# A change to a kernel

A Trainium2 kernel in raw Bass. Each change is traced through the code before it is run; then its result is given, and at the end why.

## The inputs

From the reference program:

~~~python
kernel_name = 'mk_adaln_ffn_d1_seqx_r4_6b18a5'
_drawn_inputs = setup_inputs
def setup_inputs(seed: int=0):
    np.random.seed(seed)
    _w = jnp.asarray
    def _rec_inputs():
        import jax
        import jax.numpy as jnp
        _rk = jax.random.key(seed)
        x = -0.000125 + 0.9999 * jax.random.normal(jax.random.fold_in(_rk, 1), (8, 256, 1024), jnp.float32)
        _lenS = 256 - jax.random.randint(jax.random.fold_in(_rk, 7), (8,), 0, max(1, 256 // 4) + 1, jnp.int32)
        _lenS2 = 256 - jax.random.randint(jax.random.fold_in(_rk, 8), (8,), 0, max(1, 256 // 4) + 1, jnp.int32)
        itok_B_3_7 = jax.random.randint(jax.random.fold_in(_rk, 11), (8,), 3, 8, jnp.int32)
        return (x, itok_B_3_7)
    x, itok_B_3_7 = _rec_inputs()
    def _L0_cond_setup():
        import jax, jax.numpy as jnp
        import numpy as np
        MAX_LORAS, OUT, IN = (8, 1024, 1024)
        B, S = (4, 512)
        key = jax.random.key(seed)
        k1, k2, k3 = jax.random.split(key, 3)
        x = jax.random.normal(k1, (B, S, IN), dtype=jnp.float32)
        weight = jax.random.normal(k2, (MAX_LORAS, OUT, IN), dtype=jnp.float32) * 0.02
        adapter_ids = jax.random.randint(k3, (B,), 0, MAX_LORAS, dtype=jnp.int32)
        return {'x': x, 'weight': weight, 'adapter_ids': adapter_ids}
    _L0_cond_all = _L0_cond_setup()
    _L0_cond_in = {k: v for k, v in _L0_cond_all.items() if k in ('weight',)}
    del _L0_cond_all
    def _L0_ffn_setup():
        import jax, jax.numpy as jnp
        import numpy as np
        NUM_EXPERTS = 4
        HIDDEN = 1024
        RANK = 8
        ALPHA = 8.0
        SCALE = ALPHA / RANK
        key = jax.random.key(seed)
        ks = jax.random.split(key, 6)
        B, T, H, E, R = (4, 1024, HIDDEN, NUM_EXPERTS, RANK)
        x = jax.random.normal(ks[0], (B, T, H), dtype=jnp.float32)
        W_up = jax.random.normal(ks[1], (H, H), dtype=jnp.float32) / np.sqrt(H)
        gate_w = jax.random.normal(ks[2], (E, H), dtype=jnp.float32) / np.sqrt(H)
        expert_bias = jnp.zeros((E,), dtype=jnp.float32)
        lora_A = jax.random.normal(ks[3], (E, R, H), dtype=jnp.float32) / np.sqrt(H)
        lora_B = jax.random.normal(ks[4], (E, H, R), dtype=jnp.float32) * 0.01
        return {'x': x, 'W_up': W_up, 'gate_w': gate_w, 'expert_bias': expert_bias, 'lora_A': lora_A, 'lora_B': lora_B}
    _L0_ffn_all = _L0_ffn_setup()
    _L0_ffn_in = {k: v for k, v in _L0_ffn_all.items() if k in ('W_up', 'gate_w', 'expert_bias', 'lora_A', 'lora_B')}
    del _L0_ffn_all
    return {'x': x, 'itok_B_3_7': itok_B_3_7, 'L0_cond_weight': _L0_cond_in['weight'], 'L0_ffn_W_up': _L0_ffn_in['W_up'], 'L0_ffn_gate_w': _L0_ffn_in['gate_w'], 'L0_ffn_expert_bias': _L0_ffn_in['expert_bias'], 'L0_ffn_lora_A': _L0_ffn_in['lora_A'], 'L0_ffn_lora_B': _L0_ffn_in['lora_B']}
def setup_inputs(seed=0):
    import zlib
    import numpy as np
    out = dict(_drawn_inputs(seed))
    spreads = {'L0_ffn_expert_bias': (0.0, 0.8)}
    factors = {'L0_ffn_gate_w': 4.311, 'L0_ffn_lora_A': 3.694, 'L0_ffn_lora_B': 3.695}
    for name, (base, spread) in spreads.items():
        noise = np.random.default_rng([zlib.crc32(name.encode()), seed]).standard_normal(out[name].shape)
        drawn = base * np.exp(spread * noise) if base else spread * noise
        out[name] = jnp.asarray(drawn.astype(out[name].dtype))
    for name, factor in factors.items():
        out[name] = (out[name] * factor).astype(out[name].dtype)
    return out
~~~

## The kernel

This version passes the check below.

~~~python
from contextlib import ExitStack
import concourse.bass as bass
from concourse import mybir
P = 128
F32 = mybir.dt.float32
F32R = mybir.dt.float32r
ALU = mybir.AluOpType
AX_X = mybir.AxisListType.X
A11, S1, A12, A22, S2, S3, S4 = range(7)
A21 = S1
B11, B21, B22, T1, T2, T3, T4 = range(7)
B12 = T4
def build(nc, xT, x, ids, w, w_up, gl, lora_b, bias, out):
    B, S, H = x.shape
    KC = H // P
    OC = H // P
    T = S // P
    A = w.shape[0] // OC
    E = bias.shape[1]
    ER = lora_b.shape[0]
    R = ER // E
    GL = ER + E
    Q = OC // 2
    HALF = H // 2
    RAWS = 7
    RING = 4
    AHEAD = 3
    HALVES = 2
    HK = KC // HALVES
    QUARTERS = 4
    QK = KC // QUARTERS
    XQ = 4
    XK = KC // XQ
    XD = 2
    XS = KC // XD
    UNITS = 8
    PLAIN = 2
    QUART = HALF // 2
    GATED = (B11, B21, T2, T3)
    GATES = ((B11, 0), (B21, 1), (T2, 1), (T3, 2))
    THIN = (B22, T1, T4)
    PARTS = 7
    SUMS = 5
    STEPS = 9
    WARM = 18
    BLOCKS = B * OC
    assert T == 2 and 4 * ER == P and HALF == 512 and B >= 4 and 2 * GL <= P
    def splits_at(b, c):
        n = b * OC + c + AHEAD
        if c < OC - AHEAD or (b == 1 and c == 5) or (b > PLAIN and c < OC - 1):
            return (n,) if n < BLOCKS else ()
        return ()
    def splits_after(b):
        done = [n for c in range(OC) for n in splits_at(b, c)]
        return range(done[-1] + 1, min((b + 1) * OC + AHEAD, BLOCKS))
    UNIT_AT = {(0, 5): 0, (0, 6): 1, (0, 7): 2}
    UNITS_AFTER = range(3, UNITS)
    parts_before = [4 * min(b, PLAIN) + PARTS * max(b - PLAIN, 0) for b in range(B + 1)]
    rows_before = [4 * min(b, PLAIN) + 11 * max(b - PLAIN, 0) for b in range(B + 1)]
    sums_before = [SUMS * max(b - PLAIN, 0) for b in range(B + 1)]
    gates_before = [2 * min(b, PLAIN) + 4 * max(b - PLAIN, 0) for b in range(B + 1)]
    products_before = [PARTS * max(b - PLAIN, 0) for b in range(B + 1)]
    with ExitStack() as ctx:
        spot = (nc.sbuf_base + 31) // 32 * 32
        def place(shape):
            nonlocal spot
            at, n = spot, 4
            for d in shape[1:]:
                n *= d
            spot += (n + 31) // 32 * 32
            assert spot <= nc.sbuf_top, (spot, nc.sbuf_top)
            return at
        def sb(name, shape, dt=F32):
            return nc.alloc_sbuf_tensor_at(name, shape, dt, offset=place(shape))
        def sb_over(first, second, shape):
            at = place(shape)
            return (nc.alloc_sbuf_tensor_at(first, shape, F32, offset=at),
                    nc.alloc_sbuf_tensor_at(second, shape, F32R, offset=at))
        w_raw, w_lo = sb_over("w_raw", "w_lo", [P, RAWS, KC * P])
        w_hi = sb("w_hi", [P, RING, KC * P], F32R)
        x_at = place([P, 2, KC, S])
        x_raw = nc.alloc_sbuf_tensor_at("x_raw", [P, 2, KC, S], F32, offset=x_at)
        x_hilo = nc.alloc_sbuf_tensor_at("x_hilo", [P, 2, KC, S], F32R, offset=x_at)
        wide_stage, wide_hi = sb_over("wide_stage", "wide_hi", [P, len(GATED), Q, HALF + GL])
        thin_stage, thin_hi = sb_over("thin_stage", "thin_hi", [P, len(THIN), Q, HALF])
        wide_raw, wide_lo = sb_over("wide_raw", "wide_lo", [P, len(GATED), Q, HALF + GL])
        thin_raw, thin_lo = sb_over("thin_raw", "thin_lo", [P, len(THIN), Q, HALF])
        y_at = place([P, PARTS, Q, 2, P])
        y_raw = nc.alloc_sbuf_tensor_at("y_raw", [P, PARTS, Q, 2, P], F32, offset=y_at)
        y_parts = nc.alloc_sbuf_tensor_at("y_parts", [P, PARTS, Q, 2, P], F32R, offset=y_at)
        y_slot = Q * 2 * P * 4
        gl_raw = nc.alloc_sbuf_tensor_at("gl_raw", [P, 3 * Q, GL], F32, offset=y_at + S2 * y_slot)
        lb_raw = nc.alloc_sbuf_tensor_at("lb_raw", [P, H], F32, offset=y_at + S3 * y_slot)
        warm_f = nc.alloc_sbuf_tensor_at("warm_f", [P, 2 * S], F32, offset=y_at + S4 * y_slot)
        warm = nc.alloc_sbuf_tensor_at("warm", [P, 2 * S], F32R, offset=y_at + S4 * y_slot)
        small = sb("small", [P, 2, S])
        rows = sb("rows", [P, T, H])
        lb_parts = sb("lb_parts", [P, H], F32R)
        bias_sb = sb("bias_sb", [P, E])
        rank = sb("rank", [P, E])
        eye_f, eye = sb_over("eye_f", "eye", [P, P])
        g_kept = sb("g_kept", [P, 2, GL])
        zg = sb("zg", [P, T, GL])
        lg = sb("lg", [P, T, E])
        lmax = sb("lmax", [P, T])
        top = sb("top", [P, T, E])
        score = sb("score", [P, T, E])
        smax = sb("smax", [P, T])
        pick = sb("pick", [P, T, E])
        zm = sb("zm", [P, T, ER])
        z_parts = sb("z_parts", [P, T, P], F32R)
        zT = sb("zT", [P, T, P], F32R)
        def bank(name):
            return ctx.enter_context(nc.psum_tensor(name, [P, 512], F32))
        ps_y = [bank(f"ps_y{i}") for i in range(2)]
        def banks(name):
            return ctx.enter_context(nc.psum_tensor(name, [P, 2, 512], F32))
        ps_u, ps_v, ps_p = (banks(f"ps_{n}") for n in ("u", "v", "p"))
        ps_plain = {(0, 0): ps_u, (0, 1): ps_p[:, 0, :], (1, 0): ps_v, (1, 1): ps_p[:, 1, :]}
        def out_cols(ps):
            return ps[:, :, 0:QUART]
        def gate_out(ps):
            return ps[:, 1, QUART:QUART + GL]
        def sem(name):
            return ctx.enter_context(nc.semaphore(name))
        x_raw_in = [sem(f"x_raw_in{d}") for d in range(XD)]
        w_raw_in = [sem(f"w_raw_in{s}") for s in range(RAWS)]
        up_raw_in = [sem(f"up_raw_in{u}") for u in range(UNITS)]
        stage_in = {q: sem(f"stage_in{q}") for q in (T1, T2, T3, T4)}
        rows_in = [sem(f"rows_in{t}") for t in range(T)]
        gl_in = sem("gl_in")
        lb_in = sem("lb_in")
        bias_in = sem("bias_in")
        warm_step = sem("warm_step")
        warm_ready = sem("warm_ready")
        x_hi_ready = sem("x_hi_ready")
        x_ready = sem("x_ready")
        w_hi_ready = sem("w_hi_ready")
        w_ready = sem("w_ready")
        block_done = sem("block_done")
        up_hi_ready = sem("up_hi_ready")
        up_ready = sem("up_ready")
        t_sum = sem("t_sum")
        t_hi_ready = sem("t_hi_ready")
        t_ready = sem("t_ready")
        gl_sum = sem("gl_sum")
        gl_hi_ready = sem("gl_hi_ready")
        gl_ready = sem("gl_ready")
        lb_hi_ready = sem("lb_hi_ready")
        lb_ready = sem("lb_ready")
        eye_step = sem("eye_step")
        eye_ready = sem("eye_ready")
        rank_ready = sem("rank_ready")
        y_small_ready = sem("y_small_ready")
        y_full_ready = sem("y_full_ready")
        y_sum = sem("y_sum")
        y_hi_ready = sem("y_hi_ready")
        y_ready = sem("y_ready")
        product_done = sem("product_done")
        g_step = sem("g_step")
        z_done = sem("z_done")
        z_step = sem("z_step")
        z_parts_ready = sem("z_parts_ready")
        zt_done = sem("zt_done")
        zt_ready = sem("zt_ready")
        out_done = sem("out_done")
        row_step = sem("row_step")
        stored = [sem(f"stored{t}") for t in range(T)]
        block = ctx.enter_context(nc.Block())
        def up_hi(q, ks, cols=slice(0, HALF)):
            return wide_hi[:, GATED.index(q), ks, cols] if q in GATED else thin_hi[:, THIN.index(q), ks, cols]
        def up_stage(q, ks):
            return (wide_stage[:, GATED.index(q), ks, 0:HALF] if q in GATED else thin_stage[:, THIN.index(q), ks, :])
        def up_lo(q, ks, cols=slice(0, HALF)):
            return wide_lo[:, GATED.index(q), ks, cols] if q in GATED else thin_lo[:, THIN.index(q), ks, cols]
        def up_raw(q, ks):
            return wide_raw[:, GATED.index(q), ks, 0:HALF] if q in GATED else thin_raw[:, THIN.index(q), ks, :]
        def gate_hi(q):
            return wide_hi[:, GATED.index(q), :, HALF:HALF + GL]
        def gate_lo(q):
            return wide_lo[:, GATED.index(q), :, HALF:HALF + GL]
        def quarter_of(u):
            r, j, h = u // 4, u // 2 % 2, u % 2
            return ((B11, B12), (B21, B22))[r][h], slice(2 * j, 2 * j + 2), (r, h, j)
        def pair(j):
            return slice(2 * j, 2 * j + 2)
        T_ORDER = (T3, T1, T2, T4)
        def t_count(q, j):
            return 2 * T_ORDER.index(q) + j + 1
        SUM_ORDER = (T3, T2, T1, T4)
        def t_sum_count(q, j):
            return 2 * SUM_ORDER.index(q) + j + 1
        @block.sync
        def _(sp):
            def adapter(b):
                i = sp.value_load(ids[0:1, b:b + 1])
                i = i + (i < 0) * A
                i = i * (i > -1)
                i = i + (i > A - 1) * (A - 1 - i)
                return sp.snap(i, min_val=0, max_val=A - 1)
            def load_w(n, i):
                if n >= RAWS:
                    sp.wait_ge(block_done, n - RAWS + 1)
                sp.dma_start(w_raw[:, n % RAWS, :], w[bass.ds(i * OC + n % OC, 1), :, :].rearrange("a p n -> (a p) n")
                             ).then_inc(w_raw_in[n % RAWS], 16)
            def load_x(b):
                sp.wait_ge(block_done, b * OC)
                for d in range(XD):
                    ks = slice(d * XS, (d + 1) * XS)
                    sp.dma_start(x_raw[:, 1, ks, :], xT[b, :, ks, :]).then_inc(x_raw_in[d], 16)
            def load_unit(u):
                q, ks, (r, h, j) = quarter_of(u)
                sp.dma_start(up_raw(q, ks), w_up[r, h, j, :, :].rearrange("p (i n) -> p i n", i=2)
                             ).then_inc(up_raw_in[u], 16)
            def load_stage(q, r, h):
                for j in range(2):
                    sp.dma_start(up_stage(q, pair(j)), w_up[r, h, j, :, :].rearrange("p (i n) -> p i n", i=2)
                                 ).then_inc(stage_in[q], 16)
            def load_rows(b):
                for t in range(T):
                    if b > 0:
                        sp.wait_ge(stored[t], b * 16)
                    sp.dma_start(rows[:, t, :], x[b, t * P:(t + 1) * P, :]).then_inc(rows_in[t], 16)
            def store_rows(b, t, n):
                sp.wait_ge(row_step, rows_before[b] + n)
                sp.dma_start(out[b, t * P:(t + 1) * P, :], rows[:, t, :]).then_inc(stored[t], 16)
            def store_part(b, t, j, n):
                sp.wait_ge(row_step, rows_before[b] + n)
                part = slice(j * HALF, (j + 1) * HALF)
                sp.dma_start(out[b, t * P:(t + 1) * P, part], rows[:, t, part]).then_inc(stored[t], 16)
            def store_batch(b):
                if b < PLAIN:
                    store_rows(b, 0, 2)
                    store_rows(b, 1, 4)
                else:
                    store_rows(b, 1, 10)
                    store_rows(b, 0, 11)
            def load_blocks(first, stop, i):
                for n in range(first, min(stop, BLOCKS)):
                    if n % OC == 0:
                        i = adapter(n // OC)
                    load_w(n, i)
                return i
            i = adapter(0)
            i = load_blocks(0, 4, i)
            for n in range(4, OC):
                load_unit(n - 4)
                i = load_blocks(n, n + 1, i)
            sp.dma_start(gl_raw[:, 0:2 * Q, :], gl[:, :, :]).then_inc(gl_in, 16)
            for u in range(4, UNITS):
                load_unit(u)
            for k in range(4):
                sp.dma_start(lb_raw[k * ER:(k + 1) * ER, :], lora_b[:, :]).then_inc(lb_in, 16)
            sp.dma_start(bias_sb[:, :], bias[:, :]).then_inc(bias_in, 16)
            i = load_blocks(OC, OC + RAWS - 1, i)
            load_x(1)
            i = load_blocks(OC + RAWS - 1, OC + RAWS, i)
            load_rows(0)
            load_stage(T3, 0, 1)
            load_stage(T1, 1, 1)
            load_stage(T2, 0, 0)
            for b in range(1, B):
                if b == PLAIN:
                    sp.wait_ge(out_done, PLAIN * 4)
                    load_stage(T4, 1, 0)
                store_batch(b - 1)
                first = b * OC + RAWS
                i = load_blocks(first, first + 3, i)
                load_rows(b)
                i = load_blocks(first + 3, first + OC - 1, i)
                if b + 1 < B:
                    load_x(b + 1)
                i = load_blocks(first + OC - 1, first + OC, i)
            store_rows(B - 1, 1, 10)
            store_part(B - 1, 0, 0, 10)
            store_part(B - 1, 0, 1, 11)
            sp.wait_ge(stored[0], (B + 1) * 16)
            sp.wait_ge(stored[1], B * 16)
        @block.gpsimd
        def _(pool):
            pool.memset(eye_f[:, :], 0.0).then_inc(eye_step, 1)
            pool.wait_ge(eye_step, 1)
            pool.affine_select(out=eye_f[:, :], in_=eye_f[:, :], compare_op=ALU.not_equal, fill=1.0,
                               base=0, pattern=[[-1, P]], channel_multiplier=1).then_inc(eye_step, 1)
            for e in range(E):
                pool.memset(rank[:, e:e + 1], float(E - e)).then_inc(rank_ready, 1)
            pool.wait_ge(gl_in, 16)
            pool.tensor_tensor(gl_raw[:, 2 * Q:3 * Q, :], gl_raw[:, Q:2 * Q, :], gl_raw[:, 0:Q, :], ALU.subtract
                               ).then_inc(gl_sum, 1)
        @block.scalar
        def _(act):
            def x_hi(b, q):
                act.wait_ge(x_raw_in[q * XD // XQ], (b + 1) * 16)
                ks = slice(q * XK, (q + 1) * XK)
                act.copy(x_hilo[:, 0, ks, :], x_raw[:, 1, ks, :]).then_inc(x_hi_ready, 1)
            def first_w_hi(q):
                act.wait_ge(w_raw_in[0], 16)
                part = slice(q * QK * P, (q + 1) * QK * P)
                act.copy(w_hi[:, 0, part], w_raw[:, 0, part]).then_inc(w_hi_ready, 1)
            def w_hi_part(n):
                if n >= RING:
                    act.wait_ge(block_done, n - RING + 1)
                act.wait_ge(w_raw_in[n % RAWS], (n // RAWS + 1) * 16)
                for h in range(HALVES):
                    part = slice(h * HK * P, (h + 1) * HK * P)
                    act.copy(w_hi[:, n % RING, part], w_raw[:, n % RAWS, part]
                             ).then_inc(w_hi_ready, QUARTERS // HALVES)
            def unit_hi(u):
                q, ks, _ = quarter_of(u)
                act.wait_ge(up_raw_in[u], 16)
                act.copy(up_hi(q, ks), up_raw(q, ks)).then_inc(up_hi_ready, 1)
            def t_hi(q):
                for j in range(2):
                    act.wait_ge(t_sum, t_sum_count(q, j))
                    act.copy(up_hi(q, pair(j)), up_raw(q, pair(j))).then_inc(t_hi_ready, 1)
            def y_small(b, c):
                act.wait_ge(block_done, b * OC + c + 1)
                act.copy(small[:, c % 2, :], ps_y[c % 2][:, S:2 * S]).then_inc(y_small_ready, 1)
            def y_hi_part(p):
                act.copy(y_parts[:, p, :, 0, :], y_raw[:, p, :, 1, :]).then_inc(y_hi_ready, 1)
            def z_back(b):
                for t in range(T):
                    act.wait_ge(zt_done, b * T + t + 1)
                    act.copy(zT[:, t, :], ps_y[t][:, 0:P]).then_inc(zt_ready, 1)
            def gate_high(n):
                q, m = GATES[n]
                act.copy(gate_hi(q), gl_raw[:, m * Q:(m + 1) * Q, :]).then_inc(gl_hi_ready, 1)
            def constants():
                act.wait_ge(gl_sum, 1)
                gate_high(2)
                gate_high(3)
                act.wait_ge(lb_in, 4 * 16)
                act.copy(lb_parts[:, :], lb_raw[:, :]).then_inc(lb_hi_ready, 1)
                act.wait_ge(eye_step, 2)
                act.copy(eye[:, :], eye_f[:, :]).then_inc(eye_ready, 1)
            def first_product(b):
                for c in range(OC):
                    y_small(b, c)
                    for n in splits_at(b, c):
                        w_hi_part(n)
                    if c == 4:
                        act.wait_ge(y_full_ready, b * OC + Q)
                        y_hi_part(A11)
                        if b < PLAIN:
                            y_hi_part(A21)
                    if c == 5 and b >= PLAIN:
                        act.wait_ge(y_sum, sums_before[b] + 1)
                        y_hi_part(S3)
                    if (b, c) in UNIT_AT:
                        unit_hi(UNIT_AT[b, c])
                    if (b, c) == (0, 5):
                        act.wait_ge(gl_in, 16)
                        gate_high(0)
                        gate_high(1)
                    if (b, c) == (1, 7):
                        t_hi(T3)
                    if (b, c) == (2, 3):
                        t_hi(T2)
                    if (b, c) == (2, 5):
                        t_hi(T4)
            def plain(b):
                if b == 0:
                    unit_hi(UNITS_AFTER[0])
                act.wait_ge(y_full_ready, (b + 1) * OC)
                y_hi_part(A12)
                y_hi_part(A22)
                if b == 0:
                    for u in UNITS_AFTER[1:]:
                        unit_hi(u)
                    constants()
                else:
                    t_hi(T1)
                for q in range(XQ):
                    x_hi(b + 1, q)
                w_hi_part(splits_after(b)[0])
                z_back(b)
                for n in splits_after(b)[1:]:
                    w_hi_part(n)
            def strassen(b):
                act.wait_ge(y_sum, sums_before[b] + 3)
                y_hi_part(S2)
                act.wait_ge(y_full_ready, (b + 1) * OC)
                y_hi_part(A12)
                act.wait_ge(y_sum, sums_before[b] + 5)
                y_hi_part(S1)
                y_hi_part(A22)
                y_hi_part(S4)
                if b + 1 < B:
                    for q in range(XQ):
                        x_hi(b + 1, q)
                z_back(b)
                for n in splits_after(b):
                    w_hi_part(n)
            for d in range(XD):
                ks = slice(d * XS, (d + 1) * XS)
                act.dma_start(x_raw[:, 1, ks, :], xT[0, :, ks, :]).then_inc(x_raw_in[d], 16)
            for q in range(XQ - 1):
                x_hi(0, q)
            for q in range(QUARTERS // 2):
                first_w_hi(q)
            x_hi(0, XQ - 1)
            for q in range(QUARTERS // 2, QUARTERS):
                first_w_hi(q)
            for n in range(1, AHEAD):
                w_hi_part(n)
            for b in range(B):
                first_product(b)
                if b < PLAIN:
                    plain(b)
                else:
                    strassen(b)
        @block.vector
        def _(dve):
            def x_lo(b, q):
                dve.wait_ge(x_hi_ready, b * XQ + q + 1)
                ks = slice(q * XK, (q + 1) * XK)
                dve.tensor_tensor(x_hilo[:, 1, ks, :], x_raw[:, 1, ks, :], x_hilo[:, 0, ks, :].bitcast(F32),
                                  ALU.subtract).then_inc(x_ready, 1)
            def first_w_lo(q):
                dve.wait_ge(w_hi_ready, q + 1)
                part = slice(q * QK * P, (q + 1) * QK * P)
                dve.tensor_tensor(w_lo[:, 0, part], w_raw[:, 0, part], w_hi[:, 0, part].bitcast(F32),
                                  ALU.subtract).then_inc(w_ready, 1)
            def w_lo_part(n):
                for h in range(HALVES):
                    dve.wait_ge(w_hi_ready, n * QUARTERS + (h + 1) * (QUARTERS // HALVES))
                    part = slice(h * HK * P, (h + 1) * HK * P)
                    dve.tensor_tensor(w_lo[:, n % RAWS, part], w_raw[:, n % RAWS, part],
                                      w_hi[:, n % RING, part].bitcast(F32), ALU.subtract
                                      ).then_inc(w_ready, QUARTERS // HALVES)
            def unit_lo(u):
                q, ks, _ = quarter_of(u)
                dve.wait_ge(up_hi_ready, u + 1)
                dve.tensor_tensor(up_lo(q, ks), up_raw(q, ks), up_hi(q, ks).bitcast(F32),
                                  ALU.subtract).then_inc(up_ready, 1)
            def t_raw(q, j):
                ks = pair(j)
                if q == T3:
                    dve.wait_ge(stage_in[T1], 32)
                    dve.wait_ge(stage_in[T3], 32)
                    ins = dve.tensor_tensor(up_raw(T3, ks), up_stage(T1, ks), up_stage(T3, ks),
                                            ALU.subtract)
                elif q == T2:
                    dve.wait_ge(stage_in[T2], 32)
                    dve.wait_ge(t_sum, t_sum_count(T3, j))
                    ins = dve.tensor_tensor(up_raw(T2, ks), up_raw(T3, ks), up_stage(T2, ks),
                                            ALU.add)
                elif q == T1:
                    dve.wait_ge(t_sum, t_sum_count(T2, j))
                    ins = dve.tensor_tensor(up_raw(T1, ks), up_stage(T1, ks), up_raw(T2, ks),
                                            ALU.subtract)
                else:
                    dve.wait_ge(stage_in[T4], 32)
                    ins = dve.tensor_tensor(up_raw(T4, ks), up_stage(T4, ks), up_raw(T2, ks),
                                            ALU.subtract)
                ins.then_inc(t_sum, 1)
            def t_lo(q, j):
                dve.wait_ge(t_hi_ready, t_count(q, j))
                dve.tensor_tensor(up_lo(q, pair(j)), up_raw(q, pair(j)),
                                  up_hi(q, pair(j)).bitcast(F32), ALU.subtract).then_inc(t_ready, 1)
            def gate_low(n):
                q, m = GATES[n]
                dve.wait_ge(gl_hi_ready, n + 1)
                dve.tensor_tensor(gate_lo(q), gl_raw[:, m * Q:(m + 1) * Q, :], gate_hi(q).bitcast(F32),
                                  ALU.subtract).then_inc(gl_ready, 1)
            def lora_b_lo():
                dve.wait_ge(lb_hi_ready, 1)
                dve.tensor_tensor(lb_parts[2 * ER:P, :], lb_raw[2 * ER:P, :], lb_parts[2 * ER:P, :].bitcast(F32),
                                  ALU.subtract).then_inc(lb_ready, 1)
            def y_full(b, c):
                p = A11 if c < Q else A12
                dve.wait_ge(y_small_ready, b * OC + c + 1)
                dve.tensor_tensor(y_raw[:, p:p + 2, c % Q, 1, :],
                                  ps_y[c % 2][:, 0:S].rearrange("p (t n) -> p t n", t=T),
                                  small[:, c % 2, :].rearrange("p (t n) -> p t n", t=T), ALU.add
                                  ).then_inc(y_full_ready, 1)
            def y_add(to, a, c, op, ks=slice(0, Q)):
                dve.tensor_tensor(y_raw[:, to, ks, 1, :], y_raw[:, a, ks, 1, :], y_raw[:, c, ks, 1, :], op
                                  ).then_inc(y_sum, 1)
            def y_lo_part(b, n, p):
                dve.wait_ge(y_hi_ready, parts_before[b] + n)
                dve.tensor_tensor(y_parts[:, p, :, 1, :], y_raw[:, p, :, 1, :], y_parts[:, p, :, 0, :].bitcast(F32),
                                  ALU.subtract).then_inc(y_ready, 1)
            def add_row(b, t, j, ps, after=0):
                part = slice(j * HALF, (j + 1) * HALF)
                if after:
                    dve.wait_ge(row_step, rows_before[b] + after)
                row = rows[:, t, part].rearrange("p (h n) -> p h n", h=2)
                dve.tensor_tensor(row, ps, row, ALU.add).then_inc(row_step, 1)
            def choose(b):
                def link(i, ins):
                    ins.then_inc(z_step, 1)
                    dve.wait_ge(z_step, b * (STEPS - 1) + i)
                if b == 0:
                    dve.wait_ge(bias_in, 16)
                    dve.wait_ge(rank_ready, E)
                wide = [P, T, E]
                link(1, dve.tensor_tensor(lg[:, :, :], zg[:, :, ER:GL], bias_sb[:, :].unsqueeze(1).to_broadcast(wide),
                                          ALU.add))
                link(2, dve.reduce_max(lmax[:, :], lg[:, :, :], AX_X))
                link(3, dve.tensor_tensor(top[:, :, :], lg[:, :, :], lmax[:, :].unsqueeze(2).to_broadcast(wide),
                                          ALU.is_ge))
                link(4, dve.tensor_tensor(score[:, :, :], top[:, :, :], rank[:, :].unsqueeze(1).to_broadcast(wide),
                                          ALU.mult))
                link(5, dve.reduce_max(smax[:, :], score[:, :, :], AX_X))
                link(6, dve.tensor_tensor(pick[:, :, :], score[:, :, :], smax[:, :].unsqueeze(2).to_broadcast(wide),
                                          ALU.is_equal))
                for t in range(T):
                    ins = dve.tensor_tensor(zm[:, t, :].rearrange("p (e r) -> p e r", r=R),
                                            zg[:, t, 0:ER].rearrange("p (e r) -> p e r", r=R),
                                            pick[:, t, :].unsqueeze(2).to_broadcast([P, E, R]), ALU.mult)
                link(7, ins)
                quads = z_parts[:, :, :].rearrange("p t (k j n) -> p t k j n", k=2, j=2)
                for t in range(T):
                    twice = zm[:, t, :].unsqueeze(1).to_broadcast([P, 2, ER])
                    ins = dve.tensor_copy(quads[:, t, :, 0, :], twice)
                link(8, ins)
                for t in range(T):
                    twice = zm[:, t, :].unsqueeze(1).to_broadcast([P, 2, ER])
                    dve.tensor_tensor(quads[:, t, :, 1, :], twice, quads[:, t, :, 0, :].bitcast(F32), ALU.subtract
                                      ).then_inc(z_parts_ready, 1)
            def first_product(b):
                for c in range(OC):
                    if c == OC - 1 and b >= PLAIN:
                        dve.wait_ge(y_full_ready, b * OC + c)
                        y_add(S2, A22, S3, ALU.subtract, slice(0, Q - 1))
                    y_full(b, c)
                    if c == 3 and b >= PLAIN:
                        dve.wait_ge(y_full_ready, b * OC + Q)
                        y_add(S3, A11, A21, ALU.subtract)
                        dve.wait_ge(y_sum, sums_before[b] + 1)
                    for n in splits_at(b, c):
                        w_lo_part(n)
                    if c == 4:
                        y_lo_part(b, 1, A11)
                        if b < PLAIN:
                            y_lo_part(b, 2, A21)
                    if (b, c) == (0, 6):
                        gate_low(0)
                        gate_low(1)
                    if (b, c) in UNIT_AT:
                        unit_lo(UNIT_AT[b, c])
                    if b == 1 and c >= 4:
                        t_raw((T3, T2)[(c - 4) // 2], c % 2)
                    if b == PLAIN and c in (2, 3):
                        t_raw(T4, c - 2)
                    if b == PLAIN and c in (4, 5):
                        if c == 4:
                            dve.wait_ge(t_sum, t_sum_count(T4, 1))
                        t_lo(T2, c - 4)
                    if b == PLAIN and c == 6:
                        t_lo(T4, 0)
            def plain(b):
                if b == 0:
                    unit_lo(UNITS_AFTER[0])
                y_lo_part(b, 3, A12)
                y_lo_part(b, 4, A22)
                if b == 0:
                    for u in UNITS_AFTER[1:]:
                        unit_lo(u)
                    gate_low(2)
                    gate_low(3)
                    lora_b_lo()
                else:
                    for j in range(2):
                        t_raw(T1, j)
                    for j in range(2):
                        t_lo(T3, j)
                    for j in range(2):
                        t_lo(T1, j)
                for q in range(XQ):
                    x_lo(b + 1, q)
                dve.wait_ge(z_done, b + 1)
                dve.tensor_copy(zg[:, 0, :], gate_out(ps_u)).then_inc(g_step, 1)
                dve.tensor_copy(zg[:, 1, :], gate_out(ps_v)).then_inc(g_step, 1)
                dve.wait_ge(g_step, gates_before[b] + 2)
                choose(b)
                for n in splits_after(b):
                    w_lo_part(n)
                for i, (t, j) in enumerate(((0, 0), (0, 1), (1, 0), (1, 1))):
                    dve.wait_ge(rows_in[t], (b + 1) * 16)
                    dve.wait_ge(out_done, b * 4 + i + 1)
                    add_row(b, t, j, out_cols(ps_plain[t, j]) if j == 0 else
                            ps_plain[t, j].rearrange("p (h n) -> p h n", h=2))
            def strassen(b):
                dve.wait_ge(y_full_ready, (b + 1) * OC)
                y_add(S2, A22, S3, ALU.subtract, slice(Q - 1, Q))
                dve.wait_ge(y_sum, sums_before[b] + 3)
                y_lo_part(b, 2, S3)
                y_add(S4, A12, S2, ALU.subtract)
                y_add(S1, A21, A22, ALU.add)
                dve.wait_ge(y_sum, sums_before[b] + 5)
                y_lo_part(b, 3, S2)
                dve.wait_ge(rows_in[0], (b + 1) * 16)
                dve.wait_ge(product_done, products_before[b] + 1)
                dve.tensor_copy(g_kept[:, 0, :], gate_out(ps_u)).then_inc(g_step, 1)
                add_row(b, 0, 0, out_cols(ps_u))
                y_lo_part(b, 4, A12)
                y_lo_part(b, 5, S1)
                y_lo_part(b, 6, A22)
                y_lo_part(b, 7, S4)
                dve.wait_ge(rows_in[1], (b + 1) * 16)
                dve.wait_ge(product_done, products_before[b] + 2)
                dve.tensor_copy(g_kept[:, 1, :], gate_out(ps_v)).then_inc(g_step, 1)
                add_row(b, 1, 1, out_cols(ps_v))
                add_row(b, 1, 0, out_cols(ps_v))
                if b == PLAIN:
                    t_lo(T4, 1)
                dve.wait_ge(product_done, products_before[b] + 3)
                dve.wait_ge(g_step, gates_before[b] + 2)
                dve.tensor_tensor(zg[:, 1, :], gate_out(ps_u), g_kept[:, 1, :], ALU.add).then_inc(g_step, 1)
                add_row(b, 1, 0, out_cols(ps_u), after=3)
                add_row(b, 1, 1, out_cols(ps_u), after=2)
                add_row(b, 0, 1, out_cols(ps_u))
                if b + 1 < B:
                    x_lo(b + 1, 0)
                dve.wait_ge(product_done, products_before[b] + 4)
                dve.tensor_tensor(zg[:, 0, :], gate_out(ps_p), g_kept[:, 0, :], ALU.add).then_inc(g_step, 1)
                dve.wait_ge(g_step, gates_before[b] + 4)
                choose(b)
                if b + 1 < B:
                    x_lo(b + 1, 1)
                dve.wait_ge(product_done, products_before[b] + 5)
                add_row(b, 1, 1, ps_u[:, 0, :].rearrange("p (h n) -> p h n", h=2), after=5)
                if b + 1 < B:
                    x_lo(b + 1, 2)
                    x_lo(b + 1, 3)
                for n in splits_after(b):
                    w_lo_part(n)
                lora_before = PLAIN * 4 + (b - PLAIN) * 4
                dve.wait_ge(out_done, lora_before + 1)
                add_row(b, 1, 1, ps_y[1][:, :].rearrange("p (h n) -> p h n", h=2), after=7)
                dve.wait_ge(out_done, lora_before + 2)
                add_row(b, 0, 0, out_cols(ps_p), after=1)
                dve.wait_ge(out_done, lora_before + 3)
                add_row(b, 1, 0, ps_v[:, 0, :].rearrange("p (h n) -> p h n", h=2), after=4)
                dve.wait_ge(out_done, lora_before + 4)
                dve.wait_ge(product_done, products_before[b] + 7)
                add_row(b, 0, 1, ps_u[:, 0, :].rearrange("p (h n) -> p h n", h=2), after=6)
            dve.memset(warm_f[:, :], 0.0).then_inc(warm_step, 1)
            dve.wait_ge(warm_step, 1)
            dve.tensor_copy(warm[:, :], warm_f[:, :]).then_inc(warm_ready, 1)
            for q in range(XQ - 1):
                x_lo(0, q)
            for q in range(QUARTERS // 2):
                first_w_lo(q)
            x_lo(0, XQ - 1)
            for q in range(QUARTERS // 2, QUARTERS):
                first_w_lo(q)
            for n in range(1, AHEAD):
                w_lo_part(n)
            for b in range(B):
                first_product(b)
                if b < PLAIN:
                    plain(b)
                else:
                    strassen(b)
        @block.tensor
        def _(pe):
            def warm_up():
                pe.wait_ge(warm_ready, 1)
                for _ in range(WARM):
                    pe.matmul(ps_y[0][:, :], warm[:, 0:P], warm[:, :], start=True, stop=True)
            def first_product(b):
                for c in range(OC):
                    n = b * OC + c
                    if n >= 2:
                        pe.wait_ge(y_full_ready, n - 1)
                    if c == 1 and b > PLAIN:
                        pe.wait_ge(row_step, rows_before[b] - 3)
                    for k in range(KC):
                        if n == 0 and k % QK == 0:
                            pe.wait_ge(w_ready, k // QK + 1)
                        elif k % HK == 0:
                            pe.wait_ge(w_ready, n * QUARTERS + (k // HK + 1) * (QUARTERS // HALVES))
                        if c == 0 and k % XK == 0:
                            pe.wait_ge(x_ready, b * XQ + k // XK + 1)
                        if k % 2 == 0:
                            for i in (k, k + 1):
                                pe.matmul(ps_y[c % 2][:, :], w_hi[:, n % RING, i * P:(i + 1) * P], x_hilo[:, :, i, :],
                                          start=(i == 0), stop=False)
                            for i in (k, k + 1):
                                last = pe.matmul(ps_y[c % 2][:, S:2 * S], w_lo[:, n % RAWS, i * P:(i + 1) * P],
                                                 x_hilo[:, 0, i, :], start=False, stop=(i == KC - 1))
                    last.then_inc(block_done, 1)
            def quarter_wide(ps, p, q, k, start, stop, gated):
                for n, (y, up) in enumerate(((0, up_hi), (0, up_lo), (1, up_hi))):
                    for h in range(2):
                        end = (h + 1) * QUART + (GL if h == 1 and gated else 0)
                        last = pe.matmul(ps[:, h, 0:end - h * QUART], y_parts[:, p, k, y, :],
                                         up(q, k, slice(h * QUART, end)), start=start and n == 0,
                                         stop=stop and n == 2, skip_group_check=True)
                return last
            def quarter(ps, p, q, k, start, stop):
                pe.matmul(ps, y_parts[:, p, k, 0, :], up_hi(q, k), start=start, stop=False,
                          skip_group_check=True)
                pe.matmul(ps, y_parts[:, p, k, 0, :], up_lo(q, k), start=False, stop=False,
                          skip_group_check=True)
                return pe.matmul(ps, y_parts[:, p, k, 1, :], up_hi(q, k), start=False, stop=stop,
                                 skip_group_check=True)
            def transpose_z(b):
                for t in range(T):
                    pe.wait_ge(z_parts_ready, b * T + t + 1)
                    pe.matmul(ps_y[t][:, 0:P], z_parts[:, t, :], eye[:, :], start=True, stop=True
                              ).then_inc(zt_done, 1)
            def add_lora(b, t, j, ps, start=False):
                pe.wait_ge(zt_ready, b * T + t + 1)
                pe.matmul(ps, zT[:, t, :], lb_parts[:, j * HALF:(j + 1) * HALF],
                          start=start, stop=True, skip_group_check=True).then_inc(out_done, 1)
            def add_lora_wide(b, t, j, ps):
                pe.wait_ge(zt_ready, b * T + t + 1)
                for h in range(2):
                    first = j * HALF + h * QUART
                    last = pe.matmul(ps[:, h, 0:QUART], zT[:, t, :], lb_parts[:, first:first + QUART],
                                     start=False, stop=True, skip_group_check=True)
                last.then_inc(out_done, 1)
            def plain(b):
                def term(t, j, c):
                    left = ((A11, A12), (A21, A22))[t][c // Q]
                    right = ((B11, B12), (B21, B22))[c // Q][j]
                    if j == 0:
                        return quarter_wide(ps_plain[t, j], left, right, c % Q, c == 0, False, True)
                    return quarter(ps_plain[t, j], left, right, c % Q, c == 0, False)
                if b == 0:
                    pe.wait_ge(gl_ready, 2)
                for c in range(OC):
                    if b == 0 and c % 2 == 0:
                        pe.wait_ge(up_ready, c + 2)
                    if c == 0:
                        pe.wait_ge(y_ready, parts_before[b] + 2)
                    if c == Q:
                        pe.wait_ge(y_ready, parts_before[b] + 4)
                    term(0, 1, c)
                    term(0, 0, c)
                    last = term(1, 0, c)
                last.then_inc(z_done, 1)
                if b == 0:
                    pe.wait_ge(eye_ready, 1)
                    pe.wait_ge(lb_ready, 1)
                for c in range(OC):
                    if c == Q + 2:
                        transpose_z(b)
                    term(1, 1, c)
                add_lora_wide(b, 0, 0, ps_plain[0, 0])
                add_lora(b, 0, 1, ps_plain[0, 1])
                add_lora_wide(b, 1, 0, ps_plain[1, 0])
                add_lora(b, 1, 1, ps_plain[1, 1])
            def product(b, n, ps, p, q, start):
                for k in range(Q):
                    last = quarter_wide(ps, p, q, k, start and k == 0, False, True)
                last.then_inc(product_done, 1)
            def product_thin(b, n, ps, p, q, start):
                for k in range(Q):
                    last = quarter(ps, p, q, k, start and k == 0, False)
                    if n == 6 and k == 1:
                        transpose_z(b)
                last.then_inc(product_done, 1)
            def strassen(b):
                y_before = parts_before[b]
                rows_done = rows_before[b]
                first = b == PLAIN
                if first:
                    pe.wait_ge(row_step, rows_done)
                    pe.wait_ge(gl_ready, len(GATES))
                pe.wait_ge(y_ready, y_before + 1)
                product(b, 1, ps_u, A11, B11, True)
                pe.wait_ge(y_ready, y_before + 2)
                if first:
                    pe.wait_ge(t_ready, t_count(T3, 1))
                product(b, 2, ps_v, S3, T3, True)
                pe.wait_ge(y_ready, y_before + 3)
                pe.wait_ge(row_step, rows_done + 1)
                if first:
                    pe.wait_ge(t_ready, t_count(T2, 1))
                product(b, 3, ps_u, S2, T2, False)
                pe.wait_ge(y_ready, y_before + 4)
                product(b, 4, ps_p, A12, B21, True)
                pe.wait_ge(y_ready, y_before + 5)
                pe.wait_ge(row_step, rows_done + 6)
                product_thin(b, 5, ps_u[:, 0, :], S1, T1, True)
                if first:
                    pe.wait_ge(t_ready, t_count(T4, 1))
                pe.wait_ge(row_step, rows_done + 3)
                pe.wait_ge(y_ready, y_before + 6)
                product_thin(b, 6, ps_v[:, 0, :], A22, T4, True)
                pe.wait_ge(zt_ready, b * T + 2)
                add_lora(b, 1, 1, ps_y[1][:, :], True)
                add_lora_wide(b, 0, 0, ps_p)
                add_lora(b, 1, 0, ps_v[:, 0, :])
                pe.wait_ge(row_step, rows_done + 7)
                add_lora(b, 0, 1, ps_u[:, 0, :])
                pe.wait_ge(y_ready, y_before + 7)
                product_thin(b, 7, ps_u[:, 0, :], S4, B22, False)
            warm_up()
            for b in range(B):
                first_product(b)
                if b < PLAIN:
                    plain(b)
                else:
                    strassen(b)
def kernel(x, itok_B_3_7, L0_cond_weight, L0_ffn_W_up, L0_ffn_gate_w, L0_ffn_expert_bias, L0_ffn_lora_A,
           L0_ffn_lora_B):
    import numpy as np
    import concourse.bacc as bacc
    from concourse.bass_utils import run_bass_kernel_spmd
    x, ids, w, w_up, gate_w, bias, lora_a, lora_b = (np.asarray(a) for a in (
        x, itok_B_3_7, L0_cond_weight, L0_ffn_W_up, L0_ffn_gate_w, L0_ffn_expert_bias, L0_ffn_lora_A,
        L0_ffn_lora_B))
    B, S, H = x.shape
    A = w.shape[0]
    E, R, _ = lora_a.shape
    C = H // P
    arrays = {
        "xT": x.reshape(B, S, C, P).transpose(0, 3, 2, 1),
        "x": x,
        "ids": ids.reshape(1, B),
        "w": w.reshape(A, C, P, C, P).transpose(0, 1, 4, 3, 2).reshape(A * C, P, H),
        "w_up": w_up.T.reshape(2, 2, 2, P, 2, H // 2).transpose(0, 4, 1, 3, 2, 5).reshape(2, 2, 2, P, H),
        "gl": np.concatenate([lora_a.reshape(E * R, H), gate_w]).T.reshape(C, P, E * R + E).transpose(1, 0, 2),
        "lora_b": lora_b.transpose(0, 2, 1).reshape(E * R, H),
        "bias": np.broadcast_to(bias, (P, E)),
    }
    arrays = {k: np.ascontiguousarray(a) for k, a in arrays.items()}
    nc = bacc.Bacc("TRN2", target_bir_lowering=False, num_devices=1, dynamic_dma_scratch_size=1024)
    args = {k: nc.dram_tensor(f"{k}_dram", a.shape, mybir.dt.from_np(a.dtype), kind="ExternalInput").ap()
            for k, a in arrays.items()}
    out = nc.dram_tensor("out_dram", x.shape, F32, kind="ExternalOutput").ap()
    build(nc, *args.values(), out)
    r = run_bass_kernel_spmd(nc, [{f"{k}_dram": a for k, a in arrays.items()}], core_ids=[0])
    return r.results[0]["out_dram"]
~~~

## The check

Each version is built for the chip and then run in the instruction-level simulator with its race detector on. The run must end, and the outputs must be finite and agree with the reference within bounds. A version can fail by a data race, a semaphore race, a deadlock, NaN or inf, wrong values, a read of memory that it has not written, or a refusal by the build. The simulator fills memory that was never written with NaN and refuses most reads of bytes that still belong to an earlier tile.

## Change 1, to the kernel above

~~~diff
--- before.py
+++ after.py
@@ -228,6 +228,10 @@
                 sp.wait_ge(row_step, rows_before[b] + n)
                 part = slice(j * HALF, (j + 1) * HALF)
                 sp.dma_start(out[b, t * P:(t + 1) * P, part], rows[:, t, part]).then_inc(stored[t], 16)
+            def store_quarter(b, t, j, n):
+                sp.wait_ge(row_step, rows_before[b] + n)
+                part = slice(j * QUART, (j + 1) * QUART)
+                sp.dma_start(out[b, t * P:(t + 1) * P, part], rows[:, t, part]).then_inc(stored[t], 16)
             def store_batch(b):
                 if b < PLAIN:
                     store_rows(b, 0, 2)
@@ -271,10 +275,11 @@
                 if b + 1 < B:
                     load_x(b + 1)
                 i = load_blocks(first + OC - 1, first + OC, i)
-            store_rows(B - 1, 1, 10)
-            store_part(B - 1, 0, 0, 10)
-            store_part(B - 1, 0, 1, 11)
-            sp.wait_ge(stored[0], (B + 1) * 16)
+            store_rows(B - 1, 1, 11)
+            store_part(B - 1, 0, 0, 11)
+            store_quarter(B - 1, 0, 2, 12)
+            store_quarter(B - 1, 0, 3, 13)
+            sp.wait_ge(stored[0], (B + 2) * 16)
             sp.wait_ge(stored[1], B * 16)
         @block.gpsimd
         def _(pool):
@@ -622,6 +627,8 @@
                     x_lo(b + 1, 1)
                 dve.wait_ge(product_done, products_before[b] + 5)
                 add_row(b, 1, 1, ps_u[:, 0, :].rearrange("p (h n) -> p h n", h=2), after=5)
+                if b == B - 1:
+                    add_row(b, 0, 1, ps_u[:, 0, :].rearrange("p (h n) -> p h n", h=2), after=6)
                 if b + 1 < B:
                     x_lo(b + 1, 2)
                     x_lo(b + 1, 3)
@@ -635,8 +642,16 @@
                 dve.wait_ge(out_done, lora_before + 3)
                 add_row(b, 1, 0, ps_v[:, 0, :].rearrange("p (h n) -> p h n", h=2), after=4)
                 dve.wait_ge(out_done, lora_before + 4)
-                dve.wait_ge(product_done, products_before[b] + 7)
-                add_row(b, 0, 1, ps_u[:, 0, :].rearrange("p (h n) -> p h n", h=2), after=6)
+                if b < B - 1:
+                    dve.wait_ge(product_done, products_before[b] + 7)
+                    add_row(b, 0, 1, ps_u[:, 0, :].rearrange("p (h n) -> p h n", h=2), after=6)
+                else:
+                    dve.wait_ge(row_step, rows_before[b] + 8)
+                    for h in range(2):
+                        dve.wait_ge(product_done, products_before[b] + 7 + h)
+                        part = slice(HALF + h * QUART, HALF + (h + 1) * QUART)
+                        dve.tensor_tensor(rows[:, 0, part], ps_u[:, h, 0:QUART], rows[:, 0, part], ALU.add
+                                          ).then_inc(row_step, 1)
             dve.memset(warm_f[:, :], 0.0).then_inc(warm_step, 1)
             dve.wait_ge(warm_step, 1)
             dve.tensor_copy(warm[:, :], warm_f[:, :]).then_inc(warm_ready, 1)
@@ -707,12 +722,12 @@
                 pe.wait_ge(zt_ready, b * T + t + 1)
                 pe.matmul(ps, zT[:, t, :], lb_parts[:, j * HALF:(j + 1) * HALF],
                           start=start, stop=True, skip_group_check=True).then_inc(out_done, 1)
-            def add_lora_wide(b, t, j, ps):
+            def add_lora_wide(b, t, j, ps, start=False):
                 pe.wait_ge(zt_ready, b * T + t + 1)
                 for h in range(2):
                     first = j * HALF + h * QUART
                     last = pe.matmul(ps[:, h, 0:QUART], zT[:, t, :], lb_parts[:, first:first + QUART],
-                                     start=False, stop=True, skip_group_check=True)
+                                     start=start, stop=True, skip_group_check=True)
                 last.then_inc(out_done, 1)
             def plain(b):
                 def term(t, j, c):
@@ -755,6 +770,14 @@
                     if n == 6 and k == 1:
                         transpose_z(b)
                 last.then_inc(product_done, 1)
+            def product_last(ps, p, q):
+                for h in range(2):
+                    cols = slice(h * QUART, (h + 1) * QUART)
+                    for k in range(Q):
+                        for n, (y, up) in enumerate(((0, up_hi), (0, up_lo), (1, up_hi))):
+                            last = pe.matmul(ps[:, h, 0:QUART], y_parts[:, p, k, y, :], up(q, k, cols), start=False,
+                                             stop=k == Q - 1 and n == 2, skip_group_check=True)
+                    last.then_inc(product_done, 1)
             def strassen(b):
                 y_before = parts_before[b]
                 rows_done = rows_before[b]
@@ -787,10 +810,16 @@
                 add_lora(b, 1, 1, ps_y[1][:, :], True)
                 add_lora_wide(b, 0, 0, ps_p)
                 add_lora(b, 1, 0, ps_v[:, 0, :])
-                pe.wait_ge(row_step, rows_done + 7)
-                add_lora(b, 0, 1, ps_u[:, 0, :])
-                pe.wait_ge(y_ready, y_before + 7)
-                product_thin(b, 7, ps_u[:, 0, :], S4, B22, False)
+                if b < B - 1:
+                    pe.wait_ge(row_step, rows_done + 7)
+                    add_lora(b, 0, 1, ps_u[:, 0, :])
+                    pe.wait_ge(y_ready, y_before + 7)
+                    product_thin(b, 7, ps_u[:, 0, :], S4, B22, False)
+                else:
+                    pe.wait_ge(row_step, rows_done + 8)
+                    add_lora_wide(b, 0, 1, ps_u, True)
+                    pe.wait_ge(y_ready, y_before + 7)
+                    product_last(ps_u, S4, B22)
             warm_up()
             for b in range(B):
                 first_product(b)
~~~

### Trace

1. Hunks, in order.
- `store_quarter`: new SP helper, storing `rows[:, t, j*QUART:(j+1)*QUART]` and incrementing `stored[t]`.
- SP tail: thresholds 10/10/11 become 11/11/12/13; the final wait on `stored[0]` becomes `(B + 2) * 16`.
- DVE `strassen`, after product 5: in the last batch an added `add_row(b, 0, 1, ps_u[:, 0, :], after=6)`.
- DVE end: last batch waits `row_step` +8, then does two quarter adds from `ps_u[:, h, 0:QUART]` behind `product_done` +7 and +8.
- `add_lora_wide` gains `start`.
- `product_last`: new, S4 by B22 in two column halves, one per bank of `ps_u`.
- PE end: last batch waits `row_step` +8, runs `add_lora_wide(b, 0, 1, ps_u, True)`, then `product_last`.

2. Constants: B=8, H=1024, HALF=512, QUART=256, Q=4, OC=8, ER=32, GL=36. `rows_before[7]` = 8 + 55 = 63, `products_before[7]` = 35, `parts_before[7]` = 43. No batch follows 7, so extra counts there cannot shift the base of a later batch. Entries 0 to 7 of the tables still describe batches 0 to 6, of which 2 to 6 keep 11 row steps and 7 products.

3. Row steps of batch 7, in DVE order:
- 1: (0,0) from ps_u
- 2: (1,1) from ps_v
- 3: (1,0) from ps_v
- 4: (1,0) from ps_u
- 5: (1,1) from ps_u
- 6: (0,1) from ps_u
- 7: (1,1) with product 5
- 8: (0,1) with product 5, new
- 9: (1,1) from ps_y[1]
- 10: (0,0) from ps_p
- 11: (1,0) from ps_v
- 12 and 13: the two quarters

The `after` values are 6 for step 8, 7 for step 9, 1 for step 10 and 4 for step 11. Each names the previous writer of that half row: (0,1) was last written at 6, (1,1) at 7, (0,0) at 1, (1,0) at 4. The skill's Vector engine page warns that DRAIN does not protect a same-engine read after write, so these waits matter, and all are present.

4. Do the quarter adds have that protection too? They read `rows[:, 0, 512:768]` and `rows[:, 0, 768:1024]`, last written at step 8. `dve.wait_ge(row_step, rows_before[b] + 8)` stands before the loop, and each quarter touches its own columns, so h=1 needs no wait on h=0.

5. Stores. `store_rows(7, 1, 11)` waits 74; row 1 is last written at steps 9 and 11. `store_part(7, 0, 0, 11)` reads columns 0:512, last written at step 10. `store_quarter` with j=2 reads 512:768 behind step 12, which is h=0 (`HALF + 0`). With j=3 it reads 768:1024 behind step 13. While j=2 is being stored DVE may write 768:1024, which is disjoint. No store reads unfinished bytes.

6. `stored[0]`: batches 0 to 6 store row tile 0 once each, 7 increments of 16; batch 7 adds one part and two quarters, 3 more. The total is 10 × 16 = 160, and (B+2)×16 = 160. `stored[1]`: 8 × 16 = 128, as waited. The final wait needs the complete total, so no partial DMA increments of another transfer can satisfy it. `load_rows(7)` waits for 112 before batch 7 stores anything.

7. Arithmetic of the (0,1) half. The old path leaves product 5 in `ps_u[:, 0, :]`, adds lora and S4·B22 onto it, and adds the sum to the row. The new path adds product 5 at step 8, then lora + S4·B22 afterwards. Is product 5 counted twice? Only if PSUM kept it. `start=True` on lora h=0 clears bank 0's bits and overwrites columns 0:256; the stale product 5 in columns 256:512 of bank 0 is never read again, because the quarter read is `ps_u[:, h, 0:QUART]`. It counts once.

8. Bank 1 of `ps_u`. Its bits were set by products 1 and 3. Lora h=1 has `start=True` and writes `ps_u[:, 1, 0:256]`, clearing that bank's bits and overwriting. `product_last` uses `start=False` on exactly the columns lora wrote, so all 12 matmuls per half accumulate. The starts lie in different banks, so neither start clears the other's group. Other callers of `add_lora_wide` keep the default False.

9. Column mapping. `first = 512 + h*256` in `lb_parts` for h=0,1; `up(q, k, cols)` selects B22 columns 0:256 and 256:512 of its half; DVE adds to rows 512:768 and 768:1024. These agree. B22 is in `THIN`, so `thin_hi[:, 0, k, cols]` and `thin_lo` have legal indices. All of B22 was ready since `up_ready` reached 8 in batch 0. The operands are the float32r views with 256 moving columns, output 256 fp32 within one bank. The hi·hi, hi·lo, lo·hi terms match `quarter`.

10. Can lora overwrite `ps_u` while DVE still reads it? The last reads of bank 0 are steps 7 and 8; bank 1 was last read at steps 4 to 6 and by the `zg` gate read. PE waits `row_step` 71, which is step 8. The gate read incremented `g_step`, and DVE waited `gates_before[b] + 4` on it before `choose`, ahead of step 8. Both banks are free.

11. Could DVE and PE meet in one bank during the tail? After `product_done` 42, PE writes only `ps_u[:, 1, 0:256]`, bank 1, while DVE reads bank 0. DVE reads bank 1 after 43. Steps 9 to 11 read ps_y[1], ps_p bank pair and ps_v bank 0, whose last writes are the lora matmuls behind `out_done` +1, +2, +3. PE is then in ps_u only. The PSUM page's bank × quadrant rule is kept.

12. `product_done` values: products 1 to 6 reach 41; h=0 gives 42, h=1 gives 43. The increment sits on the last matmul of each half, and the TensorE page states that matmuls complete in program order. Only PE increments this semaphore. DVE's waits are 42 and 43, so each names a single increment.

13. Deadlock? PE at `row_step` 71 has already issued products 5 and 6 and three lora groups. DVE step 8 needs `product_done` 40 and row step 69 only. Product 6 needs `z_parts_ready`, from `choose`, which precedes the product 5 wait. Then DVE waits `out_done` +1 to +3, already issued, and +4, which PE issues after step 8. `product_last` needs `y_ready` 50, from `y_lo_part(b, 7, S4)`, far earlier on DVE. SP waits 74 to 76 with nobody depending on it. No cycle forms.

14. New instruction legality: the quarter add has one PSUM input and one SBUF input, fp32, [128, 256] on both and on the output, in place at identical addresses. The `add_row` at step 8 has the same shape as step 7. The DMA of 256 columns is 1 KiB per partition on both sides. No buffer grows.

15. Weighing: the riskiest new access is the `start=True` lora write into both banks of `ps_u`, closed by `pe.wait_ge(row_step, rows_done + 8)` together with DVE's wait on `g_step` +4. The next is the split read at `product_done` +7, closed by the halves lying in different banks. Counts, columns and sums agree, so the forecast is that the version passes; the only rounding change is the order of the final sum.

Verdict before the run: it passes the check (chance of passing: 95 in 100).

### Result

The version passed the check. It also gave the right result on a Trainium2 chip.

## Why change 1 passed

A near version failed with a data race:

~~~text
PsumBankConflict: PSUM bank conflict (core 0): DVE READ(ps_u) and the earlier PE WRITE(ps_u) both use PSUM bank 2, partitions 0-31, and nothing orders them: the earlier instruction is PE instruction #2183 and engine DVE is only synchronized with PE instructions through #2180.
Prior Instruction I-5188 :  PE Matmult out=[dt.float32@ps_u_set+256:[[1024, 128], [1, 256]]] in=[dt.float32r@thin_hi_57_set+1792:[[6144, 128], [1, 256]], dt.float32r@y_parts_63_set+7040:[[7168, 128], [1, 128]]] start_tensor_calc=False stop_tensor_calc=True tile_size=(128, 128) tile_position=(0, 0)  update:S[product_done]++1
[cut]
~~~

From that version to this one (the hunks that bear on the fault; one other is left out):

~~~diff
--- before.py
+++ after.py
@@ -628,4 +628,6 @@
                 dve.wait_ge(product_done, products_before[b] + 5)
                 add_row(b, 1, 1, ps_u[:, 0, :].rearrange("p (h n) -> p h n", h=2), after=5)
+                if b == B - 1:
+                    add_row(b, 0, 1, ps_u[:, 0, :].rearrange("p (h n) -> p h n", h=2), after=6)
                 if b + 1 < B:
                     x_lo(b + 1, 2)
@@ -645,10 +647,10 @@
                     add_row(b, 0, 1, ps_u[:, 0, :].rearrange("p (h n) -> p h n", h=2), after=6)
                 else:
-                    dve.wait_ge(row_step, rows_before[b] + 6)
+                    dve.wait_ge(row_step, rows_before[b] + 8)
                     for h in range(2):
                         dve.wait_ge(product_done, products_before[b] + 7 + h)
                         part = slice(HALF + h * QUART, HALF + (h + 1) * QUART)
-                        dve.tensor_tensor(rows[:, 0, part], ps_u[:, 0, h * QUART:(h + 1) * QUART], rows[:, 0, part],
-                                          ALU.add).then_inc(row_step, 1)
+                        dve.tensor_tensor(rows[:, 0, part], ps_u[:, h, 0:QUART], rows[:, 0, part], ALU.add
+                                          ).then_inc(row_step, 1)
             dve.memset(warm_f[:, :], 0.0).then_inc(warm_step, 1)
             dve.wait_ge(warm_step, 1)
@@ -721,10 +723,10 @@
                 pe.matmul(ps, zT[:, t, :], lb_parts[:, j * HALF:(j + 1) * HALF],
                           start=start, stop=True, skip_group_check=True).then_inc(out_done, 1)
-            def add_lora_wide(b, t, j, ps):
+            def add_lora_wide(b, t, j, ps, start=False):
                 pe.wait_ge(zt_ready, b * T + t + 1)
                 for h in range(2):
                     first = j * HALF + h * QUART
                     last = pe.matmul(ps[:, h, 0:QUART], zT[:, t, :], lb_parts[:, first:first + QUART],
-                                     start=False, stop=True, skip_group_check=True)
+                                     start=start, stop=True, skip_group_check=True)
                 last.then_inc(out_done, 1)
             def plain(b):
@@ -770,11 +772,10 @@
                 last.then_inc(product_done, 1)
             def product_last(ps, p, q):
-                for k in range(Q - 1):
-                    quarter(ps, p, q, k, False, False)
                 for h in range(2):
                     cols = slice(h * QUART, (h + 1) * QUART)
-                    for n, (y, up) in enumerate(((0, up_hi), (0, up_lo), (1, up_hi))):
-                        last = pe.matmul(ps[:, cols], y_parts[:, p, Q - 1, y, :], up(q, Q - 1, cols), start=False,
-                                         stop=n == 2, skip_group_check=True)
+                    for k in range(Q):
+                        for n, (y, up) in enumerate(((0, up_hi), (0, up_lo), (1, up_hi))):
+                            last = pe.matmul(ps[:, h, 0:QUART], y_parts[:, p, k, y, :], up(q, k, cols), start=False,
+                                             stop=k == Q - 1 and n == 2, skip_group_check=True)
                     last.then_inc(product_done, 1)
             def strassen(b):
@@ -810,11 +811,14 @@
                 add_lora_wide(b, 0, 0, ps_p)
                 add_lora(b, 1, 0, ps_v[:, 0, :])
-                pe.wait_ge(row_step, rows_done + 7)
-                add_lora(b, 0, 1, ps_u[:, 0, :])
-                pe.wait_ge(y_ready, y_before + 7)
                 if b < B - 1:
+                    pe.wait_ge(row_step, rows_done + 7)
+                    add_lora(b, 0, 1, ps_u[:, 0, :])
+                    pe.wait_ge(y_ready, y_before + 7)
                     product_thin(b, 7, ps_u[:, 0, :], S4, B22, False)
                 else:
-                    product_last(ps_u[:, 0, :], S4, B22)
+                    pe.wait_ge(row_step, rows_done + 8)
+                    add_lora_wide(b, 0, 1, ps_u, True)
+                    pe.wait_ge(y_ready, y_before + 7)
+                    product_last(ps_u, S4, B22)
             warm_up()
             for b in range(B):
~~~

The easiest place to break is the tail of batch 7. DVE drains the first half of the (0,1) result as soon as `product_done` reaches 42, while PE is still multiplying the second half.

The near version kept both halves in `ps_u[:, 0, :]`. Its DVE read `ps_u[:, 0, h * QUART:(h + 1) * QUART]`, and its PE wrote `ps[:, cols]`. The message names that bank: PE #2183 writes at `ps_u_set+256` and increments `product_done`, while DVE is synchronized only through #2180. The gap of three fits the three h=1 matmuls. The columns differ but the bank is shared. The PSUM skill page says that simultaneous accesses collide by bank × quadrant, not by address, so it is an error on a chip too wherever the two overlap in time.

This version gives each half its own bank. PE writes `ps[:, h, 0:QUART]` and DVE reads `ps_u[:, h, 0:QUART]`, so after 42 PE touches only the second bank of `ps_u`.

That move forces the rest. Product 5 lies across the first bank, so it is added to the row beforehand by the new `add_row(..., after=6)`. Then `pe.wait_ge(row_step, rows_done + 8)` holds PE until that read is over, and `add_lora_wide(b, 0, 1, ps_u, True)` starts both banks afresh. The `product_last` matmuls with `start=False` then accumulate onto lora alone.

The trace in hindsight. The forecast was right, and for the real reason. Step 11 decided it: after `product_done` 42 PE writes only the second bank of `ps_u` while DVE reads the first. Steps 7, 8 and 10 close what the move needs: product 5 counted once, both banks restarted, and the overwrite held until row step 71.

The recount agrees: bases 63, 35 and 43, thirteen row steps, stores behind 74 to 76, `stored[0]` at 160, `product_done` 41 before the halves and 43 after, 12 matmuls per half. One sentence of step 11 is too strong: "PE is then in ps_u only" holds once `out_done` has reached +3. At row steps 9 and 10 DVE has waited only for +1 and +2, so PE may still be writing lora into `ps_p` or `ps_v`. Those are other banks than the one DVE reads at that point, so the conclusion stands. No step rested on left-out lines. The pass and the chip run leave no doubt of the trace open on values; the absence of a collision on the chip rests on the bank split, which the trace derived.

To carry over. When a PSUM result is split so that one engine drains the first part while TensorE still writes the second, check that the parts lie in different banks (or quadrants), not merely different columns. Then check that whatever the new bank layout overwrites was read out first, and that each bank's first matmul restarts it.
